# A change to a kernel

A Trainium2 kernel in raw Bass. Each change is traced through the code before it is run; then its result is given, and at the end why.

## The inputs

From the reference program:

~~~python
kernel_name = 'mk_adj_ffn_d4_adj_r2_8b2232'
~~~

The reference program's inputs, by name, type and shape:

~~~text
x: float32 [64, 128, 128]
adj: float32 [64, 128, 128]
L0_gnn_W_rel: float32 [128, 128]
L0_gnn_b_rel: float32 [128]
L0_gnn_W_root: float32 [128, 128]
L0_gnn_ln_gamma: float32 [128]
L0_gnn_ln_beta: float32 [128]
L0_ffn_U_i: float32 [128, 128]
L0_ffn_V_i: float32 [128, 128]
L0_ffn_b_i: float32 [128]
L0_ffn_U_f: float32 [128, 128]
L0_ffn_V_f: float32 [128, 128]
L0_ffn_b_f: float32 [128]
L0_ffn_U_c: float32 [128, 128]
L0_ffn_V_c: float32 [128, 128]
L0_ffn_b_c: float32 [128]
L0_ffn_U_o: float32 [128, 128]
L0_ffn_V_o: float32 [128, 128]
L0_ffn_b_o: float32 [128]
L1_gnn_weight: float32 [256, 128]
L1_gnn_bias: float32 [128]
L1_ffn_Wr: float32 [128, 8]
L1_ffn_br: float32 [8]
L1_ffn_W1: float32 [8, 128, 256]
L1_ffn_b1: float32 [8, 256]
L1_ffn_W2: float32 [8, 256, 128]
L1_ffn_b2: float32 [8, 128]
L1_ffn_gamma: float32 [128]
L1_ffn_beta: float32 [128]
L2_gnn_Wq: float32 [128, 128]
L2_gnn_Wk: float32 [128, 128]
L2_gnn_Wv: float32 [128, 128]
L2_gnn_Wo: float32 [128, 128]
L2_gnn_bo: float32 [128]
L2_ffn_Wr: float32 [128, 8]
L2_ffn_W1s: float32 [128, 512]
L2_ffn_b1s: float32 [512]
L2_ffn_W2s: float32 [512, 128]
L2_ffn_b2s: float32 [128]
L2_ffn_W1p: float32 [8, 128, 512]
L2_ffn_b1p: float32 [8, 512]
L2_ffn_W2p: float32 [8, 512, 128]
L2_ffn_b2p: float32 [8, 128]
L3_gnn_weight: float32 [128, 128]
L3_gnn_bias: float32 [128]
L3_ffn_router_w: float32 [32, 128]
L3_ffn_router_b: float32 [32]
L3_ffn_W1: float32 [32, 128, 32]
L3_ffn_b1: float32 [32, 32]
L3_ffn_W2: float32 [32, 32, 128]
L3_ffn_b2: float32 [32, 128]
~~~

## The kernel

This version passes the check below. Parts that the changes do not touch are left out, as marked.

~~~python
import concourse.bass as bass
from concourse import mybir
from contextlib import ExitStack
FP32 = mybir.dt.float32
INT32 = mybir.dt.int32
UINT32 = mybir.dt.uint32
ALU = mybir.AluOpType
ACT = mybir.ActivationFunctionType
AX = mybir.AxisListType
P = 128
B, T, H = 64, 128, 128
G = 4
NG = B // G
GW = G * T
# ... lines 15 to 19 left out
HEADS = 8
HD = H // HEADS
HP = 32
HC = P // HP
NC = HEADS // HC
# ... lines 25 to 32 left out
def pipelined(eng, n, parts):
    depth = max(lag for lag, _ in parts)
    first = depth + 2 + depth % 2
    def one(j):
        for lag, emit in parts:
            if 0 <= j - lag < n:
                emit(j - lag, (j - lag) % 2, (j - lag) // 2)
    for j in range(first):
        one(j)
    with eng.Fori(first // 2, n // 2) as half:
        for u in range(2):
            for lag, emit in parts:
                emit(2 * half + (u - lag), (u - lag) % 2, half + (u - lag) // 2)
    for j in range(n, n + depth):
        one(j)
# ... lines 48 to 53 left out
def unrolled(n, parts):
    in_turn(n, [(lag, lambda i, emit=emit: emit(i, i % 2, i // 2)) for lag, emit in parts])
def reused(eng, sem, i, lag, per=1):
    if isinstance(i, int) and i < lag:
        return
    eng.wait_ge(sem, (i - (lag - 1)) * per)
def program(nc, a, out):
    ctx = ExitStack()
    with ctx:
# ... lines 63 to 68 left out
        def lb(name, shape, dt=FP32):
            return layers[0].enter_context(nc.sbuf_tensor(name, shape, dt))
# ... lines 71 to 76 left out
        def sems(phase, names):
            release()
            held.extend(nc.alloc_semaphore(name=f"{phase}_{n}") for n in names.split())
            return type("Signals", (), dict(zip(names.split(), held)))
        X = sb("X", [P, B * H])
# ... lines 82 to 84 left out
        EXP = sb("EXP", [P, 6144])
        BANKS = ctx.enter_context(nc.psum_tensor("BANKS", [P, 8, 512], FP32))
        PS = [BANKS[:, k, :] for k in range(8)]
        ident = sb("ident", [P, P])
        ones = sb("ones", [P, P])
# ... lines 90 to 101 left out
        WC = sb("WC", [P, 2, GW])
        WD = sb("WD", [P, 2, GW])
# ... lines 104 to 108 left out
        def cols(t, i, w=GW, at=0, n=None):
            n = w if n is None else n
            return t[:, i * w + at:i * w + at + n] if isinstance(i, int) else t[:, bass.ds(i * w + at, n)]
        def tile(t, k):
            return t[:, k * T:(k + 1) * T]
# ... lines 114 to 120 left out
        setup = type("Signals", (), {n: ctx.enter_context(nc.semaphore("setup_" + n)) for n in ("zero", "const", "load")})
# ... lines 122 to 149 left out
        with nc.Block() as block:
            @block.gpsimd
            def _(pool):
                pool.memset(ident[:], 0.0).then_inc(s.zero, 1)
# ... lines 154 to 157 left out
                pool.wait_ge(s.zero, 1)
# ... lines 159 to 169 left out
        s = sems("l0", "in0 in1 adjT_ps adjT raw mv var rstd t1 t2 t3 t3b t4 r2 xn x1 h_ps hT hw_ps hw conv relu back x2 "
# ... lines 171 to 175 left out
        with nc.Block() as block:
            @block.sync
            def _(sp):
                def load(i, par, half):
# ... lines 180 to 182 left out
                    sp.dma_start(cols(X, i).rearrange("p (b j) -> p b j", b=G), dgroup(x_v, i)).then_inc(sin, 16)
                pipelined(sp, NG, [(0, load)])
            @block.vector
            def _(v):
# ... lines 187 to 189 left out
                def norm(i, par, half):
# ... lines 191 to 195 left out
                    v.tensor_tensor(cols(X, i), cols(X, i), WC[:, par], ALU.add).then_inc(s.x1, 1)
                def add(i, par, half):
                    v.wait_ge(s.back, i + 1)
                    v.wait_ge(s.x1, i + 1)
                    v.tensor_tensor(cols(X, i), cols(X, i), PS[4], ALU.add).then_inc(s.x2, 1)
# ... lines 201 to 225 left out
            def _(pe):
# ... lines 227 to 240 left out
                def conv(i, par, half):
# ... lines 242 to 245 left out
                    for k in range(G):
                        last = pe.matmul(tile(PS[3], k), tile(WC2[:, par], k), cols(AT, i, GW, k * T, T),
                                         start=False, stop=True, skip_group_check=True)
                    last.then_inc(s.conv, 1)
                def back(i, par, half):
                    pe.wait_ge(s.relu, i + 1)
                    reused(pe, s.x2, i, 1)
                    transpose4(pe, PS[4], WD[:, par], s.back)
# ... lines 254 to 258 left out
                pipelined(pe, NG, [(2, conv), (1, hT), (0, adjacency), (2, back), (1, project), (3, xT)])
            FEAT_v = FEAT[:].rearrange("p (t b) -> p b t", b=B)
            @block.scalar
            def _(act):
                def adjT(i, par, half):
                    act.wait_ge(s.adjT_ps, i + 1)
                    act.copy(cols(AT, i), PS[0]).then_inc(s.adjT, 1)
# ... lines 266 to 269 left out
                def hw(i, par, half):
                    act.wait_ge(s.hw_ps, i + 1)
                    act.copy(WC2[:, par], PS[2]).then_inc(s.hw, 1)
                def relu(i, par, half):
                    act.wait_ge(s.conv, i + 1)
                    reused(act, s.back, i, 2)
                    act.activation(WD[:, par], PS[3], ACT.Relu, bias=W["b0"][:]).then_inc(s.relu, 1)
                def xT(i, par, half):
                    act.wait_ge(s.x_ps, i + 1)
                    dst = FEAT_v[:, G * i:G * i + G, :] if isinstance(i, int) else FEAT_v[:, bass.ds(i * G, G), :]
                    act.copy(dst, PS[5].rearrange("p (b t) -> p b t", b=G)).then_inc(s.xT, 1)
                act.wait_ge(load0, N0)
                pipelined(act, NG, [(2, relu), (1, hT), (0, adjT), (1, hw), (3, xT)])
        layer()
        s = sems("rnn", "zero x_even x_odd g i o gt it ot hc ig c ct h w")
# ... lines 285 to 296 left out
        with nc.Block() as block:
# ... lines 298 to 304 left out
            def _(pool):
                pool.memset(HS[:, 0:B], 0.0).then_inc(s.zero, 1)
                pool.memset(cell[:, 1, :], 0.0).then_inc(s.zero, 1)
            @block.tensor
            def _(pe):
                half = STEPS * B // 2
                def inputs(j, par, gate_at, part):
                    gate = "ico"[gate_at]
                    pe.matmul(PS[2 * gate_at + par][:, part * half:(part + 1) * half], wr["U" + gate][:],
                              cols(FEAT, j, STEPS * B, part * half, half), start=(part == 0), stop=False,
                              skip_group_check=True)
                def turn(j, par, prefetch):
                    for u in range(STEPS):
                        step = j * STEPS + u
                        pe.wait_ge(s.h if step else s.zero, step if step else 2)
                        for gate_at, (gate, sem) in enumerate(zip("ico", (s.i, s.g, s.o))):
                            pe.matmul(PS[2 * gate_at + par][:, u * B:(u + 1) * B], wr["V" + gate][:],
                                      cols(HS, j, STEPS * B, u * B, B), start=False, stop=True,
# ... lines 323 to 325 left out
                        for _ in range(2 if prefetch and u < 6 else 3):
                            pe.matmul(PS[7][:, 0:half], ident[:], cols(FEAT, j, STEPS * B, 0, half), start=True, stop=True)
# ... lines 328 to 334 left out
            def _(act):
                def turn(j, par):
                    for u in range(STEPS):
                        step, sp_ = j * STEPS + u, u % 2
                        for at, (gate, made, done, f) in enumerate((("i", s.i, s.it, ACT.Sigmoid), ("c", s.g, s.gt, ACT.Tanh),
                                                                    ("o", s.o, s.ot, ACT.Sigmoid))):
                            act.wait_ge(made, step + 1)
                            act.activation(gates[:, at, sp_, :], PS[2 * at + par][:, u * B:(u + 1) * B], f,
# ... lines 343 to 349 left out
            def _(v):
                def turn(j, par):
                    for u in range(STEPS):
# ... lines 353 to 355 left out
                        v.tensor_tensor(hc[:, q, :], cols(HS, j, STEPS * B, u * B, B), cell[:, 1 - q, :],
# ... lines 357 to 363 left out
                        v.wait_ge(s.ot, step + 1)
                        v.wait_ge(s.ct, step + 1)
                        v.tensor_tensor(cols(HS, j, STEPS * B, (u + 1) * B, B), gates[:, 2, q, :], tanhc[:, q, :],
                                        ALU.mult).then_inc(s.h, 1)
                v.wait_ge(s.zero, 2)
# ... lines 369 to 371 left out
        s = sems("l1", "w in0 in1 sum inv inv2 adjn adjT_ps adjT h h_ps x1 raw mv var rstd xn x_ps xT xw_ps xw conv relu back x2 "
# ... lines 373 to 379 left out
        with nc.Block() as block:
            @block.sync
            def _(sp):
# ... lines 383 to 389 left out
                pipelined(sp, NG, [(0, load)])
            @block.gpsimd
            def _(pool):
                def hidden(i, par, half):
                    reused(pool, s.h_ps, i, 2)
                    src = HS_v[:, G * i:G * i + G, :] if isinstance(i, int) else HS_v[:, bass.ds(i * G, G), :]
# ... lines 396 to 400 left out
                pipelined(pool, NG, [(0, hidden), (1, dev), (3, dev2)])
            @block.vector
            def _(v):
                def rows(i, par, half):
                    v.wait_ge((s.in0, s.in1)[par], 16 * half + 16)
                    v.reduce_sum(ROWS[:, par, 0, :], STAGE[:, par].rearrange("p (b j) -> p b j", b=G), AX.X).then_inc(s.sum, 1)
                    v.wait_ge(s.sum, i + 1)
                    v.tensor_scalar(ROWS[:, par, 1, :], ROWS[:, par, 0, :], DENOM_EPS, None, ALU.add).then_inc(s.inv, 1)
                    v.wait_ge(s.inv, i + 1)
                    v.reciprocal(ROWS[:, par, 0, :], ROWS[:, par, 1, :]).then_inc(s.inv2, 1)
# ... lines 411 to 415 left out
                def add(i, par, half):
                    v.wait_ge(s.h_ps, i + 1)
                    v.tensor_tensor(cols(X, i), cols(X, i), PS[0], ALU.add).then_inc(s.x1, 1)
                    wait_apart(v, s.x1, i + 1)
# ... lines 420 to 424 left out
                def add2(i, par, half):
                    v.wait_ge(s.back, i + 1)
                    v.tensor_tensor(cols(X, i), cols(X, i), PS[5], ALU.add).then_inc(s.x2, 1)
# ... lines 428 to 433 left out
                pipelined(v, NG, [(4, norm2), (2, norm), (1, add), (3, add2), (1, rows)])
            @block.tensor
            def _(pe):
                def hidden(i, par, half):
                    pe.wait_ge(s.h, i + 1)
                    reused(pe, s.x1, i, 1)
# ... lines 440 to 454 left out
                def conv(i, par, half):
# ... lines 456 to 459 left out
                    for k in range(G):
                        last = pe.matmul(tile(PS[4], k), tile(WC[:, par], k), tile(WC2[:, par], k),
                                         start=False, stop=True, skip_group_check=True)
                    last.then_inc(s.conv, 1)
                def back(i, par, half):
                    pe.wait_ge(s.relu, i + 1)
                    reused(pe, s.x2, i, 1)
                    transpose4(pe, PS[5], WD[:, par], s.back)
# ... lines 468 to 472 left out
                pipelined(pe, NG, [(3, conv), (2, xT), (0, hidden), (3, back), (2, adjT), (2, project), (4, feat)])
            @block.scalar
            def _(act):
                def adjT(i, par, half):
                    act.wait_ge(s.adjT_ps, i + 1)
                    reused(act, s.conv, i, 2)
                    act.copy(WC2[:, par], PS[1]).then_inc(s.adjT, 1)
                def xT(i, par, half):
                    act.wait_ge(s.x_ps, i + 1)
                    reused(act, s.conv, i, 2)
                    act.copy(WB[:, par], PS[2]).then_inc(s.xT, 1)
                def xw(i, par, half):
                    act.wait_ge(s.xw_ps, i + 1)
                    reused(act, s.conv, i, 2)
                    act.copy(WC[:, par], PS[3]).then_inc(s.xw, 1)
                def relu(i, par, half):
                    act.wait_ge(s.conv, i + 1)
                    reused(act, s.back, i, 2)
                    act.activation(WD[:, par], PS[4], ACT.Relu, bias=b1g[:]).then_inc(s.relu, 1)
                def feat(i, par, half):
                    act.wait_ge(s.y_ps, i + 1)
                    for k in range(G):
                        last = act.activation(cols(FEAT, i, GW, k * T, T), tile(PS[6], k), ACT.Copy,
                                              accum_out=cols(XM, i, G, k, 1))
                    last.then_inc(s.feat, 1)
                act.wait_ge(s.w, 3 * 16)
                pipelined(act, NG, [(3, relu), (2, xT), (2, adjT), (2, xw), (4, feat)])
        s = sems("route", "w br lg m nm e sm rs rw ld l1 l2 scl sc m2 nm2 e2 sm2 rs2 rw2 top idx d ed den w1 w2 idf "
# ... lines 501 to 517 left out
        W2_1 = EXP[:, 0:E1 * F1].rearrange("p (c d) -> p c d", d=H)
# ... lines 519 to 522 left out
        with nc.Block() as block:
# ... lines 524 to 537 left out
            def _(pe):
# ... lines 539 to 541 left out
                pe.matmul(PS[1][0:B, 0:E1], ones[0:B, 0:B], R[:, 4, :], start=True, stop=True).then_inc(s.ld, 1)
                pe.wait_ge(s.wd, 1)
                pe.transpose(PS[2][0:E1, 0:B], R[:, 14, :], ident[0:B, 0:B]).then_inc(s.wdT, 1)
                pe.wait_ge(s.diag2, 1)
                pe.matmul(PS[3][:, 0:4 * B], ones[0:B, :], DIAG[:].rearrange("p a b k -> p (a b k)"),
# ... lines 547 to 562 left out
            def _(v):
# ... lines 564 to 567 left out
                v.tensor_reduce(c1[:, 0:1], R[:, 0, :], AX.X, ALU.max, negate=True).then_inc(s.nm, 1)
                v.wait_ge(s.e, 1)
                v.reciprocal(R[:, 3, 0:1], c1[:, 1:2]).then_inc(s.rs, 1)
# ... lines 571 to 575 left out
                v.reciprocal(R[:, 7, :], R[:, 5, :]).then_inc(s.l2, 1)
# ... lines 577 to 581 left out
                v.tensor_reduce(c1[:, 2:3], R[:, 6, :], AX.X, ALU.max, negate=True).then_inc(s.nm2, 1)
                v.wait_ge(s.e2, 1)
                v.reciprocal(R[:, 3, 1:2], c1[:, 3:4]).then_inc(s.rs2, 1)
# ... lines 585 to 587 left out
                v.max(R[:, 12, :], R[:, 10, :]).then_inc(s.top, 1)
                v.wait_ge(s.top, 1)
# ... lines 590 to 596 left out
                v.reciprocal(R[:, 13, 0:1], R[:, 11, 2:3]).then_inc(s.w1, 1)
# ... lines 598 to 606 left out
                for k in range(2):
                    v.tensor_scalar(DIAG[:, 0, :, k], ident[0:B, 0:B], R[:, 13, k:k + 1], None, ALU.mult).then_inc(s.diag, 1)
                    last = v.tensor_scalar(DIAG[:, 1, :, k], ident[0:B, 0:B], IDXF[:, k:k + 1], None, ALU.mult)
# ... lines 610 to 618 left out
                v.reciprocal(RW0[:], WBC[:].rearrange("p (b k) -> p b k", k=2)[:, :, 0])
# ... lines 620 to 623 left out
        s = sems("ex1", "w0 w1 w2 w3 h_ps gelu y_ps fb bet m1 z raw mv var rstd n x1")
        R_W1 = 4
        s_w = (s.w0, s.w1, s.w2, s.w3)
        W1S = EXP[:, E1 * F1:E1 * F1 + R_W1 * 2 * F1].rearrange("p (a k f) -> p a k f", a=R_W1, k=2)
        HB, FB, M1, D1 = WF, WA, WB, WD
        Z1 = WC[:].rearrange("p a n -> p (a n)")[:, 0:4 * H].rearrange("p (a n) -> p a n", a=4)
        W2f = W2_1.rearrange("p c d -> p (c d)")
        with nc.Block() as block:
# ... lines 632 to 641 left out
            def _(pool):
                def biased(i):
                    reused(pool, s.y_ps, i, 2)
                    pool.tensor_scalar(FB[:, i % 2, 0:T], cols(FEAT, i, T), BM[:, i:i + 1], RW0[:, i:i + 1], ALU.add, ALU.mult
                                       ).then_inc(s.fb, 1)
                def beta(i):
                    if i % G == 0:
                        x = cols(X, i // G).rearrange("p (b h) -> p b h", b=G)
                        pool.tensor_tensor(x, x, bet[:].unsqueeze(1).to_broadcast([P, G, H]), ALU.add).then_inc(s.bet, 1)
# ... lines 651 to 659 left out
            def _(pe):
                def up(i):
                    pe.wait_ge(s_w[i % R_W1], 32 * (i // R_W1 + 1))
                    reused(pe, s.gelu, i, 2)
                    for k in range(2):
                        for c in range(C1):
                            last = pe.matmul(tile(PS[i % 2], k * C1 + c), W1S[:, i % R_W1, k, c * P:(c + 1) * P], cols(FEAT, i, T),
                                             start=True, stop=True)
                    last.then_inc(s.h_ps, 1)
                def down(i):
# ... lines 670 to 672 left out
                    pe.matmul(tile(bank, 0), FB[:, i % 2, 0:T], ident[:], start=True, stop=False)
# ... lines 674 to 698 left out
            def _(v):
                def mix(i):
                    par, bank = i % 2, PS[2 + i % 2]
                    v.wait_ge(s.m1, i + 1)
                    v.scalar_tensor_tensor(Z1[:, i % 4, :], tile(bank, 1), WBC[:, 2 * i + 1:2 * i + 2], M1[:, par, 0:H], ALU.mult, ALU.add
                                           ).then_inc(s.z, 1)
                def stats(i):
                    v.wait_ge(s.z, i + 1)
                    v.bn_stats(STATSB[:, i % 2, 0, :], Z1[:, i % 4, :]).then_inc(s.raw, 1)
                def aggr(i):
                    wait_apart(v, s.raw, i + 1)
                    v.bn_aggr(MVB[:, i % 2, 0, :], STATSB[:, i % 2, 0, :]).then_inc(s.mv, 1)
                def norm(i):
                    v.scalar_tensor_tensor(D1[:, i % 2, 0:H], Z1[:, i % 4, :], MVB[:, i % 2, 0, 0:1], gam[:], ALU.subtract, ALU.mult
                                           ).then_inc(s.n, 1)
                def residual(i):
                    v.wait_ge(s.rstd, i + 1)
                    v.wait_ge(s.n, i + 1)
                    v.wait_ge(s.bet, i // G + 1)
                    v.scalar_tensor_tensor(cols(X, i, H), D1[:, i % 2, 0:H], RSB[:, i % 2, 1, 0:1], cols(X, i, H), ALU.mult, ALU.add
                                           ).then_inc(s.x1, 1)
                v.wait_ge(load_e1, 3 * 16)
                in_turn(B, [(2, aggr), (1, mix), (3, norm), (3, residual), (1, stats)])
        layer()
        s = sems("l2a", "w zero raw mv var rstd xn x_ps xT keep v_ps v x1 scaled")
# ... lines 724 to 751 stand in the diff
                    pool.wait_ge(s.xT, i + 1)
                    pool.tensor_copy(cols(FEAT, i), WB[:, par]).then_inc(s.keep, 1)
# ... lines 754 to 760 stand in the diff
                def stats(i, par, half):
                    statistics(v, i, par, STATS, MV, s.raw, s.mv)
                def norm(i, par, half):
# ... lines 764 to 770 stand in the diff
            def _(pe):
                def xT(i, par, half):
                    pe.wait_ge(s.xn, i + 1)
                    reused(pe, s.xT, i, 1)
                    transpose4(pe, PS[0], WA[:, par], s.x_ps)
                def values(i, par, half):
                    pe.wait_ge(s.xT, i + 1)
                    reused(pe, s.v, i, 1)
# ... lines 779 to 785 stand in the diff
                def xT(i, par, half):
                    act.wait_ge(s.x_ps, i + 1)
                    reused(act, s.keep, i, 2)
                    reused(act, s.v_ps, i, 2)
                    act.copy(WB[:, par], PS[0]).then_inc(s.xT, 1)
                def values(i, par, half):
# ... lines 792 to 819 stand in the diff
                                             cols(FEAT, i, T), start=True, stop=True)
# ... lines 821 to 829 stand in the diff
                        if j % 2:
# ... lines 831 to 867 stand in the diff
                    act.wait_ge(s.qk_ps, i + 1)
                    reused(act, s.score, i, 2, 2)
                    act.copy(QKS[:, par], PS[6]).then_inc(s.qk, 1)
                def exps(i, par, half):
                    reused(act, s.pT, i, 2, 2)
                    for k in range(2):
                        act.wait_ge(s.top, 2 * i + k + 1)
                        for n in range(4):
                            j, c = 2 * k + n // 2, n % 2
# ... lines 877 to 883 stand in the diff
                    reused(v, s.ex, i, 2, 2)
                    for k in range(2):
                        v.wait_ge(s.score, 2 * i + k + 1)
                        v.tensor_reduce(NEGMAX[:, par, 4 * k:4 * k + 4].rearrange("p (j c) -> p j c", j=2),
                                        BANKS[:, 2 * k:2 * k + 2, 0:NC * T].rearrange("p j (c t) -> p j c t", c=NC),
                                        AX.X, ALU.max, negate=True).then_inc(s.top, 1)
                def weigh(i, par, half):
                    reused(v, s.pv, i, 2)
                    for k in range(2):
                        v.wait_ge(s.pT, 2 * i + k + 1)
                        adj = cols(AT, i, T).unsqueeze(1).to_broadcast([P, 4, T])
                        v.scalar_tensor_tensor(PTA[:, par, 4 * k * T:4 * (k + 1) * T].rearrange("p (n t) -> p n t", n=4),
                                               adj, ADJ_EPS, PS[4 + k].rearrange("p (n t) -> p n t", n=4),
# ... lines 897 to 910 stand in the diff
        wr2 = lb("wr2", [H, E2])
        LG = lb("LG", [P, 2, G, E2])
        TOP = lb("TOP", [P, 2, G, 8])
        IDX = lb("IDX", [P, 2, G, 8], UINT32)
        IDXG = lb("IDXG", [P, 2, G, 2])
        TH = lb("TH", [P, 2, 2, G])
        OH = lb("OH", [P, NG, G, 2, E2])
        PFA = lb("PFA", [P, NG, G, 2])
        MR = lb("MR", [P, 4, G, E2])
        MS = lb("MS", [P, E2])
        CAR = lb("CAR", [P, 4, E2])
        RB = lb("RB", [P, G, E2])
        PP = lb("PP", [P, G, 2, E2])
        EBASE = lb("EBASE", [P, G, E2])
        UPPER = lb("UPPER", [P, P])
        b1_2 = lb("b1_2", [P, C2])
        B1P = lb("B1P", [E2, F2])
        B2BC = lb("B2BC", [P, E2, H])
        B2SH = lb("B2SH", [P, H])
        ROW2 = H + 1
        R_SEND = 7
        s_sent = (s.sent0, s.sent1, s.sent2, s.sent3, s.sent4, s.sent5, s.sent6)
        OUTBOX = FEAT[:, 0:R_SEND * 2 * G * ROW2].rearrange("p (a n k w) -> p a n k w", a=R_SEND, n=2, k=G)
# ... lines 934 to 936 left out
        W1_sh, W2_sh = WC[:, 0], WC[:, 1].rearrange("p (c d) -> p c d", d=H)
        HSH = EXP[:, 0:2 * C2 * GW].rearrange("p (a n) -> p a n", a=2)
# ... lines 939 to 946 left out
        with nc.Block() as block:
# ... lines 948 to 963 left out
            def _(pool):
# ... lines 965 to 970 left out
                pool.affine_select(out=UPPER[:], in_=ones[:], compare_op=ALU.is_gt, fill=0.0, base=0,
# ... lines 972 to 986 left out
            def _(pe):
                def xT(i):
                    pe.wait_ge(s.xn, i + 1)
                    reused(pe, s.xT, i, 1)
                    for k in range(G):
                        last = pe.transpose(tile(PS[0], k), OUTBOX[:, i % R_SEND, 0, k, 0:H], ident[:])
# ... lines 993 to 1015 left out
                def rank(i):
# ... lines 1017 to 1022 left out
                    for k in range(G - 1):
                        rest = MR[:, i % 4, k, :].unsqueeze(1).to_broadcast([P, G - 1 - k, E2])
                        pe.matmul(PS[6][:, (k + 1) * E2:G * E2].rearrange("p (g e) -> p g e", e=E2), ones[:], rest,
                                  start=False, stop=False, skip_group_check=True)
                    before = CAR[:, i % 4, :].unsqueeze(1).to_broadcast([P, G, E2])
                    pe.matmul(dst.rearrange("p (g e) -> p g e", e=E2), ones[:], before,
# ... lines 1029 to 1033 left out
            def _(act):
                def xT(i):
# ... lines 1036 to 1038 left out
                    act.copy(WB[:, i % 2], PS[0]).then_inc(s.xT, 1)
                def twin(i):
                    act.wait_ge(s.xn, i + 1)
                    act.copy(OUTBOX[:, i % R_SEND, 1, :, 0:H], OUTBOX[:, i % R_SEND, 0, :, 0:H]).then_inc(s.twin, 1)
# ... lines 1043 to 1055 left out
            def _(v):
                def stats(i):
                    statistics(v, i, i % 2, STATS, MV, s.raw, s.mv)
                def norm(i):
                    slot, par = i % R_SEND, i % 2
                    v.wait_ge(s.rstd, i + 1)
                    if i >= R_SEND:
                        v.wait_ge(s_sent[slot], 2 * G * 16 * (i // R_SEND))
                    v.tensor_copy(OUTBOX_I[:, slot, :, :, H], IDS[:, :, G * i:G * i + G]).then_inc(s.ids, 1)
                    for k in range(G):
                        last = v.tensor_scalar(OUTBOX[:, slot, 0, k, 0:H], cols(X, G * i + k, H), MV[:, par, k, 0:1],
                                               RS[:, par, 1, k:k + 1], ALU.subtract, ALU.mult)
                    last.then_inc(s.xn, 1)
                def top(i):
# ... lines 1070 to 1075 left out
                    last.then_inc(s.top, 1)
                    wait_apart(v, s.top, i + 1)
# ... lines 1078 to 1082 left out
                def choice(i):
# ... lines 1084 to 1090 left out
                    v.tensor_tensor(OH[:, i], iota8[:].unsqueeze(1).unsqueeze(1).to_broadcast([P, G, 2, E2]),
                                    IDXG[:, par].unsqueeze(3).to_broadcast([P, G, 2, E2]), ALU.is_equal).then_inc(s.oh, 1)
# ... lines 1093 to 1096 left out
                    v.reduce_sum(MS[:], MR[:, ring].rearrange("p g e -> p e g"), AX.X).then_inc(s.ms, 1)
                    v.wait_ge(s.ms, i + 1)
                    v.tensor_tensor(CAR[:, (i + 1) % 4, :], CAR[:, ring, :], MS[:], ALU.add).then_inc(s.car, 1)
                def place(i):
# ... lines 1101 to 1104 left out
                    v.tensor_tensor(PP[:], OH[:, i], RB[:].unsqueeze(2).to_broadcast([P, G, 2, E2]), ALU.mult).then_inc(s.pp, 1)
                    v.wait_ge(s.pp, i + 1)
                    v.reduce_sum(PFA[:, i], PP[:], AX.X).then_inc(s.pf, 1)
                    v.wait_ge(s.pf, i + 1)
                    v.tensor_copy(POS[:, :, G * i:G * i + G].rearrange("p n g -> p g n"), PFA[:, i]).then_inc(s.pos, 1)
                def add(i):
                    v.wait_ge(s.y, i + 1)
                    v.tensor_tensor(cols(X, i), cols(X, i), PS[4 + i % 2], ALU.add).then_inc(s.add, 1)
                v.wait_ge(s.ctab, 4)
                in_turn(NG, [(1, norm), (0, stats), (3, top), (6, place), (4, choice), (4, add)])
        s = sems("ex2", "tot sh zr blank b0 ai bi nt tri cu ge sel prp prv dd row ex oneh bb bt b2 tab in0 in1 in2 in3 in4 in5 t_ps xT h_ps "
# ... lines 1116 to 1120 left out
        room = lambda at, n: EXP[:, at:at + n]
# ... lines 1122 to 1143 left out
        with nc.Block() as block:
# ... lines 1145 to 1179 left out
            def _(pe):
                pe.matmul(PS[7][:, 0:E2], ones[:], CAR[:, NG % 4, :], start=True, stop=True).then_inc(s.tot, 1)
# ... lines 1182 to 1186 left out
                def turn(t):
                    pe.wait_ge(s_in[t % R_IN], 16 * (t // R_IN + 1))
                    reused(pe, s.xT, t, 2)
                    pe.transpose(PS[t % 2][:, 0:P], XI[:, t % R_IN, 0:H], ident[:]).then_inc(s.t_ps, 1)
# ... lines 1191 to 1222 left out
            def _(v):
# ... lines 1224 to 1232 left out
                v.tensor_tensor(CUP[:], TRI[:], NTF[:].unsqueeze(1).to_broadcast([P, E2, E2]), ALU.mult).then_inc(s.cu, 1)
                v.wait_ge(s.cu, 1)
                v.reduce_sum(CUM[:], CUP[:], AX.X).then_inc(s.cu, 1)
                v.wait_ge(s.cu, 2)
                v.tensor_tensor(GE, TT.unsqueeze(2).to_broadcast([P, NT2, E2]), CUM[:].unsqueeze(1).to_broadcast([P, NT2, E2]),
                                ALU.is_ge).then_inc(s.ge, 1)
                v.wait_ge(s.ge, 1)
                v.reduce_sum(TOE, GE, AX.X).then_inc(s.sel, 1)
                v.tensor_tensor(PRP, GE, NTF[:].unsqueeze(1).to_broadcast([P, NT2, E2]), ALU.mult).then_inc(s.prp, 1)
                v.wait_ge(s.prp, 1)
                v.reduce_sum(PREV, PRP, AX.X).then_inc(s.prv, 1)
                v.wait_ge(s.sel, 1)
                v.tensor_scalar(EOF[:], TOE, float(E2 - 1), None, ALU.min).then_inc(s.ex, 1)
                v.wait_ge(s.prv, 1)
                v.tensor_tensor(DD, TT, PREV, ALU.subtract).then_inc(s.dd, 1)
                v.wait_ge(s.ex, 1)
                v.tensor_scalar(ONEH, EOF[:], PIDX[:, 0:1], None, ALU.is_equal).then_inc(s.oneh, 1)
                v.tensor_copy(EOFI[:], EOF[:]).then_inc(s.ex, 1)
# ... lines 1251 to 1254 left out
                v.wait_ge(s.ex, 2)
# ... lines 1256 to 1258 left out
                v.tensor_tensor(B2BC[:], B2BC[:], B2SH[:].unsqueeze(1).to_broadcast([P, E2, H]), ALU.add).then_inc(s.b2, 1)
# ... lines 1260 to 1276 left out
        s = sems("l3", "w raw mv var rstd xn x_ps xT sw_ps sw conv x1 raw2 mv2 var2 rstd2 nb xn2 ids twin f_ps f "
                       "lg_ps lg top idx idf hot ms car rk rb pp pf pos neg posw dw dws g1 ctab got0 got1 got2 half used blank "
                       "sent0 sent1 sent2 sent3 sent4 sent5 sent6")
        s_got = (s.got0, s.got1, s.got2)
        GOT = EXP[:, 0:3 * 2 * GW].rearrange("p (a n k) -> p a n k", a=3, n=2)
# ... lines 1282 to 1313 left out
        W1_3 = EXP[:, 3072:3072 + E3 * F3]
        load_e3 = ctx.enter_context(nc.semaphore("load_e3"))
        with nc.Block() as block:
# ... lines 1317 to 1341 left out
            def _(pool):
# ... lines 1343 to 1348 left out
                pool.affine_select(out=UPPER3[:], in_=ones[:], compare_op=ALU.is_gt, fill=0.0, base=0,
# ... lines 1350 to 1368 left out
            def _(pe):
# ... lines 1370 to 1379 left out
                def conv(i):
                    bank = PS[2 + i % 2]
                    reused(pe, s.x1, i, 2)
                    pe.matmul(bank.rearrange("p (g h) -> p g h", g=G), ones[0:1, :], b3row[:].unsqueeze(1).to_broadcast([1, G, H]),
# ... lines 1384 to 1420 left out
            def _(act):
                def xT(i):
                    act.wait_ge(s.x_ps, i + 1)
                    reused(act, s.sw_ps, i, 2)
                    act.copy(WB[:, i % 2], PS[0]).then_inc(s.xT, 1)
                def support(i):
                    act.wait_ge(s.sw_ps, i + 1)
                    reused(act, s.conv, i, 2)
                    act.copy(WC2[:, i % 2], PS[1]).then_inc(s.sw, 1)
                def norm2(i):
                    slot, par = i % R_SEND3, i % 2
# ... lines 1432 to 1437 left out
                    act.copy(OUTBOX3[:, slot, :, 0:H], cols(X, i).rearrange("p (k h) -> p k h", k=G)).then_inc(s.twin, 1)
                def feat(i):
                    act.wait_ge(s.f_ps, i + 1)
                    reused(act, s.lg_ps, i, 2)
                    act.copy(WF[:, i % 2], PS[4]).then_inc(s.f, 1)
                in_turn(NG, [(1, xT), (1, support), (3, norm2), (3, feat)])
            @block.vector
            def _(v):
# ... lines 1446 to 1461 left out
                def add(i):
                    v.wait_ge(s.conv, i + 1)
                    v.scalar_tensor_tensor(cols(X, i), PS[2 + i % 2], 0.0, cols(X, i), ALU.max, ALU.add).then_inc(s.x1, 1)
                    wait_apart(v, s.x1, i + 1)
                    statistics(v, i, i % 2, STATSB, MVB, s.raw2, s.mv2)
                def shift(i):
                    slot, par = i % R_SEND3, i % 2
                    v.wait_ge(s.rstd2, i + 1)
                    if i >= R_SEND3:
                        v.wait_ge(s_sent3[slot], G * 16 * (i // R_SEND3))
                    v.tensor_copy(OUTBOX3_I[:, slot, :, H + 2], IDS3[:, G * i:G * i + G]).then_inc(s.ids, 1)
# ... lines 1473 to 1475 left out
                def top(i):
                    par = i % 2
                    v.wait_ge(s.lg_ps, i + 1)
                    v.tensor_tensor(LG3[:, par], PS[5][:, 0:G * E3].rearrange("p (g e) -> p g e", g=G),
                                    rb3[:].unsqueeze(1).to_broadcast([P, G, E3]), ALU.add).then_inc(s.lg, 1)
# ... lines 1481 to 1483 left out
                    last.then_inc(s.top, 1)
                    wait_apart(v, s.top, i + 1)
# ... lines 1486 to 1488 left out
                def choice(i):
# ... lines 1490 to 1494 left out
                    v.tensor_tensor(HOT[:, ring], iota32[:].unsqueeze(1).to_broadcast([P, G, E3]),
                                    IDXG3[:, par, :, 0].unsqueeze(2).to_broadcast([P, G, E3]), ALU.is_equal).then_inc(s.hot, 1)
                    v.wait_ge(s.hot, i + 1)
                    v.reduce_sum(MS3[:], HOT[:, ring].rearrange("p g e -> p e g"), AX.X).then_inc(s.ms, 1)
                    v.wait_ge(s.ms, i + 1)
                    v.tensor_tensor(CAR3[:, (i + 1) % 4, :], CAR3[:, ring, :], MS3[:], ALU.add).then_inc(s.car, 1)
                def place(i):
# ... lines 1502 to 1507 left out
                    v.reduce_sum(PF3[:, i % 2, :], PP3[:], AX.X).then_inc(s.pf, 1)
# ... lines 1509 to 1521 left out
        s = sems("ex3", "tot ai bi nt b0 tri cu zr blank ge sel prp prv ex dd row oh flip oneh tab bb bt xn t_ps xT h_ps h hT_ps hT y_ps y "
# ... lines 1523 to 1557 left out
        with nc.Block() as block:
# ... lines 1559 to 1597 left out
            def _(pe):
                pe.matmul(PS[7][:, 0:E3], ones[:], CAR3[:, NG % 4, :], start=True, stop=True).then_inc(s.tot, 1)
# ... lines 1600 to 1604 left out
                pe.transpose(PS[5][0:1, 256:256 + NT3], ROWF3[0:NT3, :], ident[0:NT3, 0:NT3]).then_inc(s.flip, 1)
# ... lines 1606 to 1610 left out
                def turn(t):
                    pe.wait_ge(s.xn, t + 1)
                    reused(pe, s.xT, t, 2)
                    pe.transpose(PS[t % 2][:, 0:P], XN3[:, t % 4, :], ident[:]).then_inc(s.t_ps, 1)
# ... lines 1615 to 1624 left out
                def flip(t):
                    q = t // 4
                    if t % 4 == 3:
                        pe.wait_ge(s.h, q + 1)
                        reused(pe, s.hT, q, 2)
                        pe.transpose(tile(PS[4], q % 2), HRAW[:, q % 2, :], ident[:]).then_inc(s.hT_ps, 1)
# ... lines 1631 to 1666 left out
            def _(v):
# ... lines 1668 to 1676 left out
                v.tensor_tensor(CUP3, TRI3, NTF3[:].unsqueeze(1).to_broadcast([P, E3, E3]), ALU.mult).then_inc(s.cu, 1)
                v.wait_ge(s.cu, 1)
                v.reduce_sum(CUM3[:], CUP3, AX.X).then_inc(s.cu, 1)
# ... lines 1680 to 1683 left out
                v.reduce_sum(TOE3, LE3, AX.X).then_inc(s.sel, 1)
                v.wait_ge(s.prp, 1)
                v.reduce_sum(PREV3, PRP3, AX.X).then_inc(s.prv, 1)
                v.wait_ge(s.sel, 1)
                v.tensor_scalar(EOF3, TOE3, float(E3 - 1), None, ALU.min).then_inc(s.ex, 1)
                v.wait_ge(s.prv, 1)
                v.tensor_tensor(DD3, PIDX3[:], PREV3, ALU.subtract).then_inc(s.dd, 1)
                v.wait_ge(s.ex, 1)
# ... lines 1692 to 1696 left out
                v.wait_ge(s.flip, 1)
# ... lines 1698 to 1718 left out
                def result(t):
                    q = t // 4
                    if t % 4 == 3:
# ... lines 1722 to 1724 left out
                        at = (4 * q) % R3
                        v.scalar_tensor_tensor(YO3[:, at:at + 4, :], PS[6 + q % 2].rearrange("p (k h) -> p k h", k=4), 0.0,
                                               XI3[:, at:at + 4, 0:H], ALU.max, ALU.add).then_inc(s.y, 1)
# ... lines 1728 to 1752 left out
~~~

## The check

Each version is built for the chip and then run in the instruction-level simulator with its race detector on. The run must end, and the outputs must be finite and agree with the reference within bounds. A version can fail by a data race, a semaphore race, a deadlock, NaN or inf, wrong values, a read of memory that it has not written, or a refusal by the build. The simulator fills memory that was never written with NaN and refuses most reads of bytes that still belong to an earlier tile.

## Change 1, to the kernel above

~~~diff
--- before.py
+++ after.py
@@ -724,28 +724,23 @@
         WqP = lb("WqP", [P, HEADS, HP])
         WkP = lb("WkP", [P, HEADS, HP])
         WvT = lb("WvT", [P, H])
-        WoP = lb("WoP", [P, NC, H])
+        WoT = lb("WoT", [P, H])
         bo_b = lb("bo_b", [P, H])
         VAL = AUX
         with nc.Block() as block:
             @block.sync
             def _(sp):
-                sp.wait_ge(s.zero, 3)
+                sp.wait_ge(s.zero, 2)
                 heads = lambda v: v.rearrange("i (h d) -> i h d", h=HEADS)
                 sp.dma_start(WqP[:, :, 0:HD], heads(a["L2_gnn_Wq_T"])).then_inc(s.w, 16)
                 sp.dma_start(WkP[:, :, 0:HD], heads(a["L2_gnn_Wk_T"])).then_inc(s.w, 16)
                 sp.dma_start(WvT[:], a["L2_gnn_Wv_T"]).then_inc(s.w, 16)
                 sp.dma_start(bo_b[:], a["L2_gnn_bo"].partition_broadcast(P)).then_inc(s.w, 16)
-                for chunk in range(NC):
-                    for tile_at in range(HC):
-                        h = HC * (tile_at % 2) + 2 * chunk + tile_at // 2
-                        sp.dma_start(WoP[HP * tile_at:HP * tile_at + HD, chunk, :],
-                                     a["L2_gnn_Wo_T"][h * HD:(h + 1) * HD, :]).then_inc(s.w, 16)
+                sp.dma_start(WoT[:], a["L2_gnn_Wo_T"]).then_inc(s.w, 16)
             @block.gpsimd
             def _(pool):
                 pool.memset(WqP[:], 0.0).then_inc(s.zero, 1)
                 pool.memset(WkP[:], 0.0).then_inc(s.zero, 1)
-                pool.memset(WoP[:], 0.0).then_inc(s.zero, 1)
                 def dev(i, par, half):
                     inverse_deviation(pool, i, par, MV, RS, s.mv, s.var, s.rstd)
                 def keep(i, par, half):
@@ -754,7 +749,7 @@
                     pool.wait_ge(s.xn, i + 1)
                     x = cols(X, i).rearrange("p (b h) -> p b h", b=G)
                     pool.tensor_tensor(x, x, bo_b[:].unsqueeze(1).to_broadcast([P, G, H]), ALU.add).then_inc(s.x1, 1)
-                pool.wait_ge(s.w, 12 * 16)
+                pool.wait_ge(s.w, 5 * 16)
                 pipelined(pool, NG, [(0, dev), (2, keep)])
             @block.vector
             def _(v):
@@ -764,7 +759,7 @@
                     v.wait_ge(s.rstd, i + 1)
                     reused(v, s.x_ps, i, 2)
                     normalise(v, i, par, WA, MV, RS, 1, s.xn)
-                v.wait_ge(s.w, 12 * 16)
+                v.wait_ge(s.w, 5 * 16)
                 v.tensor_scalar(WqP[:], WqP[:], float(HD) ** -0.5, None, ALU.mult).then_inc(s.scaled, 1)
                 pipelined(v, NG, [(1, norm), (0, stats)])
             @block.tensor
@@ -779,7 +774,7 @@
                     for k in range(G):
                         last = pe.matmul(tile(PS[1], k), tile(WB[:, par], k), WvT[:], start=True, stop=True)
                     last.then_inc(s.v_ps, 1)
-                pe.wait_ge(s.w, 12 * 16)
+                pe.wait_ge(s.w, 5 * 16)
                 pipelined(pe, NG, [(2, values), (1, xT)])
             @block.scalar
             def _(act):
@@ -792,28 +787,37 @@
                     act.wait_ge(s.v_ps, i + 1)
                     act.copy(cols(VAL, i), PS[1]).then_inc(s.v, 1)
                 pipelined(act, NG, [(2, values), (1, xT)])
-        s = sems("att", "zero qk_ps qk score top ex pT pTa vp pv inv ot y x1")
+        s = sems("att", "zero qk_ps qk score top ex pT pTa vp pv inv ot oT oc y x1")
         SW = HEADS * T
+        HD1 = HD + 1
         EXS = EXP[:, 0:2 * SW].rearrange("p (a n) -> p a n", a=2)
         PTA = EXP[:, 2 * SW:4 * SW].rearrange("p (a n) -> p a n", a=2)
+        VP = EXP[:, 4 * SW:4 * SW + 2 * HEADS * HD1].rearrange("p (a h d) -> p a h d", a=2, h=HEADS)
         QKS = WA
-        OT, INV = WC, WD
-        VP = EXP[:, 4 * SW:4 * SW + 2 * HEADS * HP].rearrange("p (a h d) -> p a h d", a=2, h=HEADS)
+        OT = WC[:, :, 0:H]
+        OTT = WC[:, :, H:2 * H]
+        INV = WD[:, :, 0:HEADS]
+        ACC = PS[7][:, 0:HEADS * HD1].rearrange("p (h d) -> p h d", h=HEADS)
+        FLIP = PS[6][:, 0:T]
+        OUT = PS[7][:, 256:256 + H]
         NEGMAX = lb("NEGMAX", [P, 2, HEADS])
+        head_of = lambda slot: HC * (slot % 2) + slot // 2
         with nc.Block() as block:
             @block.gpsimd
             def _(pool):
-                pool.memset(VP, 0.0).then_inc(s.zero, 1)
+                pool.memset(VP, 1.0).then_inc(s.zero, 1)
                 pool.wait_ge(s.zero, 1)
                 def vp(i, par, half):
                     reused(pool, s.pv, i, 2)
                     pool.tensor_copy(VP[:, par, :, 0:HD], cols(VAL, i, H).rearrange("p (h d) -> p h d", h=HEADS)
                                      ).then_inc(s.vp, 1)
-                pipelined(pool, B, [(1, vp)])
+                unrolled(B, [(1, vp)])
             @block.tensor
             def _(pe):
                 def qk(i, par, half):
                     reused(pe, s.qk, i, 1)
+                    if i >= 4:
+                        pe.wait_ge(s.oc, i - 3)
                     for at, wt in enumerate((WqP, WkP)):
                         for c in range(NC):
                             last = pe.matmul(tile(PS[6], at * NC + c), wt[:, c * HC:(c + 1) * HC, :].rearrange("p h d -> p (h d)"),
@@ -821,9 +825,10 @@
                     last.then_inc(s.qk_ps, 1)
                 def scores(i, par, half):
                     pe.wait_ge(s.qk, i + 1)
-                    reused(pe, s.ex, i, 1, 2)
                     for j in range(HC):
                         rows = slice(HP * j, HP * (j + 1))
+                        if i >= 1 and j % 2 == 0:
+                            pe.wait_ge(s.ex, 2 * (i - 1) + j // 2 + 1)
                         for c in range(NC):
                             last = pe.matmul(tile(PS[j], c), QKS[rows, par, c * T:(c + 1) * T],
                                              QKS[rows, par, (NC + c) * T:(NC + c + 1) * T], start=True, stop=True)
@@ -831,37 +836,32 @@
                             last.then_inc(s.score, 1)
                 def transpose(i, par, half):
                     for k in range(2):
-                        if not isinstance(i, int) or i >= 1:
-                            pe.wait_ge(s.pTa, 2 * i)
-                            if not isinstance(i, int) or i >= 2:
-                                pe.wait_ge(s.x1, i - 1)
+                        if i >= 1:
+                            pe.wait_ge(s.pTa, 2 * (i - 1) + k + 1)
                         pe.wait_ge(s.ex, 2 * i + k + 1)
                         for n in range(4):
                             last = pe.transpose(tile(PS[4 + k], n), tile(EXS[:, par], 4 * k + n), ident[:])
                         last.then_inc(s.pT, 1)
                 def product(i, par, half):
                     pe.wait_ge(s.vp, i + 1)
+                    pe.wait_ge(s.pTa, 2 * i + 2)
                     reused(pe, s.ot, i, 1)
-                    for k in range(NC):
-                        pe.wait_ge(s.pTa, 2 * i + k + 1)
-                        for what in range(2):
-                            for n in range(HC):
-                                h = HC * (n % 2) + 2 * k + n // 2
-                                lhsT = ones[:, 0:HP] if what else VP[:, par, h, :]
-                                at = (2 * what + k) * T
-                                last = pe.matmul(PS[7][HP * n:HP * (n + 1), at:at + T], lhsT,
-                                                 tile(PTA[:, par], 4 * k + n), start=True, stop=True)
+                    if i >= 2:
+                        pe.wait_ge(s.x1, i - 1)
+                    for slot in range(HEADS):
+                        h = head_of(slot)
+                        last = pe.matmul(ACC[:, h, :], tile(PTA[:, par], slot), VP[:, par, h, :], start=True, stop=True)
                     last.then_inc(s.pv, 1)
+                def flip(i, par, half):
+                    pe.wait_ge(s.ot, i + 1)
+                    pe.wait_ge(s.qk, min(i + 4, B))
+                    pe.transpose(FLIP, OT[:, par], ident[:]).then_inc(s.oT, 1)
                 def output(i, par, half):
-                    pe.wait_ge(s.ot, i + 1)
-                    pe.wait_ge(s.pTa, min(2 * i + 3, 2 * B) if isinstance(i, int) else 2 * i + 3)
-                    if isinstance(i, int) and i == B - 1:
-                        pe.wait_ge(s.x1, i)
-                    for k in range(NC):
-                        last = pe.matmul(PS[4][:, 0:H], OT[:, par, k * T:(k + 1) * T], WoP[:, k, :],
-                                         start=(k == 0), stop=(k == NC - 1))
-                    last.then_inc(s.y, 1)
-                pipelined(pe, B, [(1, scores), (2, transpose), (0, qk), (2, product), (3, output)])
+                    pe.wait_ge(s.oc, i + 1)
+                    pe.wait_ge(s.ot, min(i + 2, B))
+                    reused(pe, s.x1, i, 1)
+                    pe.matmul(OUT, OTT[:, par], WoT[:], start=True, stop=True).then_inc(s.y, 1)
+                unrolled(B, [(1, scores), (4, flip), (5, output), (2, transpose), (3, product), (0, qk)])
             @block.scalar
             def _(act):
                 def qk(i, par, half):
@@ -877,7 +877,11 @@
                             last = act.activation(tile(EXS[:, par], 4 * k + n), tile(PS[j], c), ACT.Exp,
                                                   bias=NEGMAX[:, par, 4 * k + n:4 * k + n + 1])
                         last.then_inc(s.ex, 1)
-                pipelined(act, B, [(1, exps), (0, qk)])
+                def turned(i, par, half):
+                    act.wait_ge(s.oT, i + 1)
+                    reused(act, s.y, i, 2)
+                    act.copy(OTT[:, par], FLIP).then_inc(s.oc, 1)
+                unrolled(B, [(4, turned), (1, exps), (0, qk)])
             @block.vector
             def _(v):
                 def tops(i, par, half):
@@ -897,14 +901,15 @@
                                                ALU.add, ALU.mult).then_inc(s.pTa, 1)
                 def divide(i, par, half):
                     v.wait_ge(s.pv, i + 1)
-                    v.reciprocal(INV[:, par, 0:NC * T], PS[7][:, NC * T:2 * NC * T]).then_inc(s.inv, 1)
+                    v.reciprocal(INV[:, par], ACC[:, :, HD]).then_inc(s.inv, 1)
                     v.wait_ge(s.inv, i + 1)
-                    reused(v, s.y, i, 2)
-                    v.tensor_tensor(OT[:, par, 0:NC * T], PS[7][:, 0:NC * T], INV[:, par, 0:NC * T], ALU.mult).then_inc(s.ot, 1)
+                    reused(v, s.oT, i, 2)
+                    v.tensor_tensor(OT[:, par].rearrange("p (h d) -> p h d", h=HEADS), ACC[:, :, 0:HD],
+                                    INV[:, par].unsqueeze(2).to_broadcast([P, HEADS, HD]), ALU.mult).then_inc(s.ot, 1)
                 def add(i, par, half):
                     v.wait_ge(s.y, i + 1)
-                    v.tensor_tensor(cols(X, i, H), cols(X, i, H), PS[4][:, 0:H], ALU.add).then_inc(s.x1, 1)
-                pipelined(v, B, [(1, tops), (2, weigh), (2, divide), (3, add)])
+                    v.tensor_tensor(cols(X, i, H), cols(X, i, H), OUT, ALU.add).then_inc(s.x1, 1)
+                unrolled(B, [(1, tops), (5, add), (2, weigh), (3, divide)])
         layer()
         s = sems("rt2", "w blank ctab raw mv var rstd xn x_ps xT lg_ps lg top idx idf d th w2 oh m ms car rk rb pp pf pos ids twin sent "
                         "sent0 sent1 sent2 sent3 sent4 sent5 sent6 h_ps gelu y add")
~~~

### Trace

1. The hunks in order.
 - l2a setup: WoP [P,2,H] becomes WoT [P,H]; eight chunk DMAs become one; one memset goes; `s.zero` 3→2, `s.w` 12→5 on pool, v and pe.
 - att names: adds `oT`, `oc`; VP is [2,8,17] in EXP; OT, OTT in WC; INV in WD; ACC = bank 7 columns 0:136, OUT = bank 7 columns 256:384, FLIP = bank 6 columns 0:128.
 - pool: memset value 1.0, full unroll.
 - pe: qk gains an `oc` wait, scores a per-pair `ex` wait, transpose a per-bank `pTa` wait; product and output are rewritten; flip is new; lags change.
 - act: `turned` is new, lag 4. v: divide reads ACC, add reads OUT, lags 3 and 5.

2. Do the l2a counts agree? The DMAs on `s.w` are WqP, WkP, WvT, bo_b, WoT: 5*16. The two remaining memsets give `s.zero` 2. WoT is written whole by its DMA, and the engines that wait `5*16` reach the full total. This closes.

3. Do layout and values hold? B=64, HEADS=8, HD=16. exps puts slot 4k+n from bank j=2k+n//2, tile c=n%2, which is head 4c+j. `head_of(slot)` = 4*(slot%2)+slot//2 gives 4*(n%2)+2k+n//2, the same head. The matmul with lhsT = PTA slot (keys by queries) and rhs = VP (keys by 17) gives queries by 17; column 16 of VP stays 1.0 because vp writes only `0:HD`, so ACC[:,h,16] is the sum. OT is queries by (h d), flip makes it (h d) by queries, and WoT has rows (h d). The values are right. Each matmul is start and stop in one, so cleared written bits hurt no partial sum. VP ends at column 4096+272=4368 of 6144.

4. Are the operands legal? reciprocal reads one PSUM input with step 17 and writes SBUF. The tensor_tensor has one PSUM and one SBUF input. GpSimd touches only EXP and VAL. All dtypes are fp32. Legal.

5. Banks 0-3: scores(i) at j=0 waits `s.ex` 2(i-1)+1, at j=2 it waits 2(i-1)+2. exps k=0 reads banks 0,1 and k=1 reads banks 2,3, each after `s.top` for that pair. For i=1 the waits are 1 and 2. This orders both readers. Banks 4,5: transpose(i), k waits `s.pTa` 2(i-1)+k+1, the weigh that reads bank 4+k; the old output no longer uses bank 4. Closed.

6. Bank 7 has two PE writers and two DVE readers. Turn j on PE, by list order: scores(j-1), flip(j-4), output(j-5), transpose(j-2), product(j-3), qk(j). At j=5, output(0) waits `s.ot` 2, so divide(0) and divide(1) have left ACC. Product(2) then waits `s.ot` 2 and `s.x1` 1, so add(0) has left OUT. At j=30: output(25) waits ot 27 and x1 25; product(27) waits ot 27 and x1 26. At the end: output(62) waits ot 64 and x1 62, output(63) waits ot 64 and x1 63. `pe.wait_ge(s.ot, min(i + 2, B))` with the `s.x1` waits closes bank 7.

7. Cycle over a middle turn? DVE turn j is tops(j-1), add(j-5), weigh(j-2), divide(j-3). Add(j-5) needs output(j-5), which needs turned(j-5) and divide(j-4), both from turn j-1. ACT turned(j-4) needs flip(j-4), early in PE turn j, and `s.y` j-5, from output(j-6). PE qk(j) needs turned(j-4), first in ACT's turn. No cycle. The tail only removes parts.

8. Bank 6: PE writes it in qk and flip; ACT reads it in its qk copy and in `turned`. Middle turn j=30: flip(26) waits `s.qk` 30, so the copy of qk(29) is done. Is turned(25), the previous FLIP reader, done? PE's qk(29) in turn 29 waited `pe.wait_ge(s.oc, i - 3)` = 26, so it is. Then qk(30) waits oc 27, so turned(26) is done. For the middle the protection of flip(i) against turned(i-1) is therefore borrowed from qk(i+3).

9. The last turns: qk stops at i=63. At turn 63, qk(63) waits oc 60, covering turned(59), so flip(60) at turn 64 is safe. Turn 64 has no qk(64). At turn 65, flip(61) waits `s.ot` 62 and `s.qk` min(65,64)=64, and writes FLIP. Its predecessor reader is turned(60), `act.copy(OTT[:, par], FLIP)`, which makes oc 61. Does anything before flip(61) wait for it?

10. PE between flip(60) and flip(61): output(59) waits oc 60, ot 61, x1 59; transpose(62) waits pTa 123,124 and ex 125,126; product(61) waits vp 62, pTa 124, ot 61, x1 60. None is oc 61; output(60), which waits oc 61, comes after flip(61) in the list.

11. Could an indirect path carry it? ACT order: turn 63 is turned(59), exps(62), qk(63); turn 64 is turned(60), exps(63). Only a wait on ex above 126, or oc 61, would follow turned(60). `s.qk` 64 and ex 126 both come from turn 63. `s.ot` 62 is divide(61), whose DVE predecessors are tops(63) (score 128, ex 124), add(59) (y 60, from output(59)), weigh(62) (pT 126, pv 61), and its own pv 62 and oT 60. scores(63) needs qk 64 and ex 126. The pool's vp waits only pv. None passes through turned(60). So flip(61)'s write and turned(60)'s read of bank 6, columns 0:128, all partitions, have no order.

12. The same for later ones: flip(62) follows oc 61 through output(60), but needs oc 62. Its other sources are divide(62) (pv 63, oT 61) and transpose(63) (ex 128), and ex 128 covers turned(60) only. flip(63) against turned(62) likewise has only oc 62 from output(61). Three pairs lie open. The PSUM page of the Trainium skill says the chip does not arbitrate a TensorE write against a ScalarE read in one bank and quadrant, and asks for a semaphore guard by bank.

13. Remaining buffers: OT slots are guarded by `reused(v, s.oT, i, 2)`, OTT by `reused(act, s.y, i, 2)`, PTA and VP by pv. INV is read after `s.inv`. They close. in_turn's body is left out; its list order is taken as in `pipelined`.

14. Weighing: values, counts, space and progress hold. The one fault is in the drain turns, where `min(i + 4, B)` saturates and no qk remains to carry the oc wait. Timing may keep the copy ahead of the flip, but a detector that goes by semaphores should see an unordered PE write and ACT read in bank 6. The forecast is a data race.

Verdict before the run: it fails with a data race (chance of passing: 9 in 100).

### Result

The version failed with a data race.

~~~text
PsumBankConflict: PSUM bank conflict (core 0): PE WRITE(BANKS) and the earlier Activation READ(BANKS) both use PSUM bank 6, partitions 0-31, and nothing orders them: the earlier instruction is Activation instruction #1704 and engine PE is only synchronized with Activation instructions through #1703.
Prior Instruction I-16285 : ACT TensorCopy wait:S[att_y]>=59 out=[dt.float32@WC_set+128:[[1024, 128], [1, 128]]] in=[dt.float32@BANKS_set+3072:[[4096, 128], [1, 128]]]  update:S[att_oc]++1
Current Instruction I-15163 :  PE Matmult wait:S[att_qk]>=64 out=[dt.float32@BANKS_set+3072:[[4096, 128], [1, 128]]] in=[dt.float32@ident_set:[[128, 128], [1, 128]], dt.float32@WC_set+512:[[1024, 128], [1, 128]]] start_tensor_calc=True stop_tensor_calc=True is_transpose=True tile_size=(128, 128) tile_position=(0, 0)  update:S[att_oT]++1
~~~

## Trying a fix

Step 11 found it: `att_y>=59` with `WC_set+128` is turned(60), the Activation reader #1704; `att_qk>=64` with `WC_set+512` is flip(61), the PE writer. Both use bank 6, `BANKS_set+3072`. A repair must make flip(i) itself wait for `s.oc` i, which also covers step 12's pairs.

~~~diff
--- before.py
+++ after.py
@@ -856,4 +856,5 @@
                     pe.wait_ge(s.ot, i + 1)
                     pe.wait_ge(s.qk, min(i + 4, B))
+                    reused(pe, s.oc, i, 1)
                     pe.transpose(FLIP, OT[:, par], ident[:]).then_inc(s.oT, 1)
                 def output(i, par, half):
~~~

`reused(pe, s.oc, i, 1)` waits for count i, so turned(i-1) has read FLIP before flip(i) writes it, in the tail as well. Turned(i-1) needs only flip(i-1) and output(i-3), both earlier on PE, so no cycle arises. The counts of banks 0-5 and 7, OT and OTT close on a recount. The risk left is a second fault hidden behind the first, in left-out lines or in values. Chance of passing: 88 in 100.

The patched version passed the check.

The run confirms the forecast: the race is gone and nothing fails behind it, though the patched version was not run on a chip. The wait cures the fault. Through flip(60) it repeats the order that qk(i+3) gave; from flip(61) on it adds the order that was missing. "Must make flip(i) itself wait" is too strict: with output listed before flip on PE, output(i-1)'s wait for `s.oc` i would stand in front of flip(i) and give the same order, by count and with `in_turn` keeping list order; that form is not run. "Needs only flip(i-1) and output(i-3)" is too narrow: Activation's queue also puts turned(i-1) behind exps(i+1) and qk(i+2), without a cycle.

## Why change 1 failed

The deciding rule is in the Trainium skill's PSUM page: two engines on one bank and quadrant need an order, since a TensorE write that meets a ScalarE read in the same cycle raises an error and can spoil the read. Before the change bank 6 had one reader, the `qk` copy, and `reused(pe, s.qk, i, 1)` guarded it. A chip is exposed; whether the two would overlap there is not run.

The trace in hindsight. The forecast of a data race was right. Steps 8 to 11 decided it: step 8 found that the middle flips borrow qk(i+3)'s wait on `oc`, and steps 9 to 11 followed flip(61) until no wait reached turned(60). Recounted, `oc` 60 at qk(63), ex 125 and 126 at transpose(62) and oT 60 at divide(61) hold as stated. Step 13 assumed the order inside the omitted `in_turn`; the numbers in the message fit it. Step 12's two later pairs are not reported, since the run stopped at the first, but the wait in the patched version covers them with 62 and 63. The other closed steps agree with its pass.

To carry over. When a buffer, such as a PSUM bank, has a reader that is awaited only by another stage of the pipeline, run the drain turns by hand after that stage has ended, and look there for a wait on the last reader, above all where a count is clamped as in `min(i + 4, B)`.
